# A change to a kernel

A Trainium2 kernel in raw Bass. Each change is traced through the code before it is run; then its result is given, and at the end why.

## The inputs

From the reference program:

~~~python
kernel_name = 'mk_decoder_preln_d1_seqx_r8_863f4c'
~~~

The reference program's inputs, by name, type and shape:

~~~text
x: float32 [64, 64, 128]
ctx_1024: float32 [64, 64, 128]
L0_attn_W_in: float32 [256, 128]
L0_attn_b_in: float32 [256]
L0_attn_W_s: float32 [128, 128]
L0_attn_b_s: float32 [128]
L0_attn_W_o: float32 [128, 128]
L0_attn_b_o: float32 [128]
L0_ffn_router_w: float32 [7, 128]
L0_ffn_routing_bias: float32 [7]
L0_ffn_sw1: float32 [352, 128]
L0_ffn_sw2: float32 [128, 352]
L0_ffn_sw3: float32 [352, 128]
L0_ffn_ew1: float32 [7, 352, 128]
L0_ffn_ew2: float32 [7, 128, 352]
L0_ffn_ew3: float32 [7, 352, 128]
~~~

## The kernel

This version passes the check below. Parts that the changes do not touch are left out, as marked.

~~~python
from contextlib import ExitStack
import numpy as np
import concourse.bass as bass
from concourse import mybir
F32 = mybir.dt.float32
F32R = mybir.dt.float32r
BF16 = mybir.dt.bfloat16
I32 = mybir.dt.int32
U32 = mybir.dt.uint32
ALU = mybir.AluOpType
ACT = mybir.ActivationFunctionType
AX_X = mybir.AxisListType.X
P = 128
NSEQ, T, D = 64, 64, 128
TOK = NSEQ * T
NT = TOK // P
CT = 4
NC = NT // CT
CW = CT * P
NE = 7
SH = NE
HID = 352
KC = 3
KW = [128, 128, HID - 256]
NS = (TOK - NE) // P + NE
NB4 = (NS + 2) // 4
ROW = D + 2
GT = 8
NG = NT // GT
CAP = TOK + P
TABLE = NE * CAP + (NS - NT) * P
EPS = 1e-5
BIG = 1e30
class Track:
    def __init__(self, sem):
        self.sem, self.n = sem, 0
    def __call__(self, ins, by=1):
        self.n += by
        ins.then_inc(self.sem, by)
        return (self.sem, self.n)
def after(eng, *marks):
    for m in marks:
        if m is not None:
            eng.wait_ge(m[0], m[1])
def program(nc, x, ctx, ctxT, w_gT, w_v, b_in, w_sT, b_s, w_oT, b_o, router, r_bias, w13, w2, out):
    pe, dve, act, pool, sp = nc.tensor, nc.vector, nc.scalar, nc.gpsimd, nc.sync
    stack = ExitStack()
    with stack:
        def sem(name):
            return stack.enter_context(nc.semaphore(name))
        def sb(name, shape, dt=F32, at=stack, side=None):
            return at.enter_context(nc.sbuf_tensor(name, shape, dt, side=side))
        pe_done, dve_done, act_done, pool_done = (Track(sem(n)) for n in ("pe_done", "dve_done", "act_done", "pool_done"))
        bank = [stack.enter_context(nc.psum_tensor(f"bank{i}", [P, 512], F32)) for i in range(8)]
        def load(eng, dst, src, name):
            s = sem(name)
            eng.dma_start(dst, src).then_inc(s, 16)
            return (s, 16)
        def rows(ap):
            return ap.rearrange("b t d -> (b t) d").rearrange("(n p) d -> p n d", p=P)
        dist = nc.dram_tensor("dist", [NSEQ, T, T], F32, kind="Internal").ap()
        routed = nc.dram_tensor("routed", [TABLE, ROW], F32, kind="Internal").ap()
        xr = sb("xr", [P, NT, D])
# ... lines 64 to 69 left out
        ident = sb("ident", [P, P])
# ... lines 71 to 76 left out
        BNR = 4
# ... lines 78 to 82 left out
        cn = sb("cn", [P, NT, D])
        middle = sb("middle", [P, NT])
        reach = sb("reach", [P, NT])
        def fetch_table(func):
            act_done(act.activation(scratch[:, :], ident[0:1, 0:1], func))
            after(act, (act_done.sem, act_done.n))
# ... lines 89 to 118 left out
        Q = NSEQ
        HT2 = T // 2
        RR = 4
        near = sb("near", [P, HT2, T], at=early, side="right")
        dd = sb("dd", [P, HT2, T], at=early, side="right")
        R = sb("R", [P, RR, T + 1])
        even = sb("even", [P, T], BF16)
        odd = sb("odd", [P, T], BF16)
        W = sb("W", [P, HT2 + 1])
        swap = sb("swap", [P, P])
        both = sb("both", [P, Q], BF16)
        crossing = sb("crossing", [P, T])
        mirror = sb("mirror", [P, 7])
        apart = sb("apart", [P, Q], BF16)
# ... lines 133 to 142 left out
        def moments(k, c, src_ready):
            g = len(bn_read) % BNR
            after(dve, src_ready, bn_read[-BNR] if len(bn_read) >= BNR else None)
            marks = [dve_done(dve.bn_stats(bn[:, g, t, :], xr[:, c * CT + t, :])) for t in range(CT)]
            for t in range(CT):
                after(dve, marks[t])
                m = dve_done(dve.bn_aggr(mvs[:, k, c * CT + t, :], bn[:, g, t, :]))
            bn_read.append(m)
            return m
        def rstd_of(k, c, m):
            s = slice(c * CT, (c + 1) * CT)
            after(dve, m)
            m = dve_done(dve.tensor_scalar(ve[:, k, s], mvs[:, k, s, 1], EPS, None, ALU.add))
            after(pool, m, m_half)
            return pool_done(pool.tensor_tensor(rstds[:, k, s], ve[:, k, s], half[:, s], ALU.pow))
        def ln_stats(k, c, src_ready):
            return rstd_of(k, c, moments(k, c, src_ready))
        def normalise(k, n, dst):
            return dve_done(dve.tensor_scalar(dst, xr[:, n, :], mvs[:, k, n, 0:1], rstds[:, k, n:n + 1], ALU.subtract, ALU.mult))
        with ExitStack() as st:
# ... lines 163 to 217 left out
            X_T, Z, SV, OUT, S_T, NORM, AB = bank[0:7]
            after(act, m_ident)
            fetch_table(ACT.Sigmoid)
            def keep_warm(count):
                for _ in range(count):
                    pe_done(pe.matmul(bank[7][:, :], warm[:, 0:P], warm[:, :], start=True, stop=True))
# ... lines 224 to 232 left out
            def fold_biases():
                after(act, m_w[3], m_w[4])
                act_done(act.mul(bias[:, 3:4], bias[:, 0:1], -1.0))
                m_nb = act_done(act.mul(bias[:, 4:5], bias[:, 2:3], -1.0))
                after(act, m_bin, m_nb)
                return act_done(act.activation(bias[:, 5:6], NORM[:, 0:1], ACT.Identity, bias=bias[:, 4:5], scale=-1.0))
# ... lines 239 to 242 left out
            SC = NSEQ // NC
            def fetch_distances(c, count=SC):
                sp.wait_ge(s_dist[c % 2], (c // 2 + 1) * 16)
                for u in range(2):
                    sp.dma_start(near[u * Q + c * SC:u * Q + c * SC + count, :, :],
                                 dist[c * SC:c * SC + count, u * HT2:(u + 1) * HT2, :]).then_inc(s_near, 16)
            def old(name, c):
                return hist.get((name, c))
            def mark(name, c, m):
                hist[(name, c)] = m
                return m
            def need(name, c):
                assert c < 0 or (name, c) in hist, (name, c)
                return hist.get((name, c))
            def span(c):
                return slice(c * CT, (c + 1) * CT)
            def stats_in(c):
                mark("mom0", c, moments(0, c, x_in[c]))
            def variance_in(c):
                mark("rstd", c, rstd_of(0, c, need("mom0", c)))
# ... lines 263 to 276 left out
            def gates_of(c):
                gate_of(c)
                value_of(c)
            def gate_of(c):
                b = c % 2
                after(pe, need("xnT", c), m_w[0], need("keep", c - 1))
                mark("Zp", c, pe_done(pe.matmul(Z[:, :], w_g[:, :], xnT[:, b, :], start=True, stop=True)))
            def value_of(c):
                b = c % 2
                after(pe, need("xnT", c), m_fold, need("tanh", c - 1))
                mark("SVp", c, pe_done(pe.matmul(SV[:, :], w_sv[:, :], xnT[:, b, :], start=True, stop=True)))
            def squash(c):
                squash_gate(c)
                squash_value(c)
            def squash_gate(c):
                b = c % 2
                after(act, need("Zp", c), need("scan", c - 2), m_bias)
                mark("keep", c, act_done(act.activation(keep[:, b, :], Z[:, :], ACT.Sigmoid, bias=bias[:, 3:4], scale=-1.0)))
            def squash_value(c):
                b = c % 2
                after(act, need("SVp", c))
                mark("tanh", c, act_done(act.activation(sv[:, b, :], SV[:, :], ACT.Tanh, bias=bias[:, 5:6], scale=-1.0)))
            def squares(c):
                b = c % 2
                after(act, cn_in[c], need("sq", c - 2))
                for t in range(CT):
                    m = act_done(act.activation(sq[:, b, t, :], cn[:, c * CT + t, :], ACT.Square, accum_out=norms[:, c, 1, t:t + 1]))
                mark("sq", c, m)
            def values(c):
                b = c % 2
                after(dve, need("keep", c), need("tanh", c))
                mark("gv", c, dve_done(dve.scalar_tensor_tensor(gv[:, b, :], keep[:, b, :], 1.0, sv[:, b, :], ALU.subtract, ALU.mult)))
            def scan_states(c):
                b = c % 2
                after(dve, need("gv", c))
                m = dve_done(dve.memset(keep[:, b, 0:CW:T], 0.0))
                after(dve, m, need("OUTp", c - 2))
                mark("scan", c, dve_done(dve.tensor_tensor_scan(h[:, b, :], keep[:, b, :], gv[:, b, :], 0.0, ALU.mult, ALU.add)))
            def project(c):
                b = c % 2
                o = OUT if c < NC - 1 else SV
                after(pe, m_bo2, need("x1", c - 1) if c < NC - 1 else need("tanh", c))
                pe_done(pe.matmul(o[:, :], one_r[:, :], bo_2[:, None, :].to_broadcast([P, CT, D]), start=True, stop=False, skip_group_check=True))
                after(pe, need("scan", c), m_w[5])
                for t in range(CT):
                    m = pe_done(pe.matmul(o[:, t * D:(t + 1) * D], h[:, b, t * P:(t + 1) * P], w_o[:, :], start=False, stop=True, skip_group_check=True))
                mark("OUTp", c, m)
            def joined(c):
                s = span(c)
                o = OUT if c < NC - 1 else SV
                after(dve, need("OUTp", c), need("xadd", c))
                mark("x1", c, dve_done(dve.tensor_tensor(xr[:, s, :], o[:, :].rearrange("p (t d) -> p t d", d=D), xr[:, s, :], ALU.add)))
            def state_stats(c):
                mark("mom1", c, moments(1, c, need("x1", c)))
# ... lines 331 to 346 left out
            def state_normed(c):
                b = c % 2
                own = 1 if c < NC - 2 else CT
                after(dve, need("rstd1", c), need("sTt", c - 2))
                for t in range(own):
                    mark("sn_dve", c, mark(("sn", t), c, normalise(1, c * CT + t, sn[:, b, t, :])))
                if own < CT:
                    after(act, need("shift1", c), need("sTt", c - 2))
                    for t in range(own, CT):
                        n = c * CT + t
                        mark("sn", c, act_done(act.activation(sn[:, b, t, :], xr[:, n, :], ACT.Identity, bias=shift1[:, b, t:t + 1], scale=rstds[:, 1, n:n + 1])))
            def state_turned(c):
                b = c % 2
                after(pe, need("sn_dve", c), need("sn", c) if c < NC - 2 else None, need("sT", c - 1))
                for t in range(CT):
                    m = pe_done(pe.transpose(S_T[:, t * P:(t + 1) * P], sn[:, b, t, :], ident[:, :]))
                m_t = mark("sTt", c, m)
                after(pe, need("halves", c), need("normT", c - 1), m_bias)
                m_nt = mark("normt", c, pe_done(pe.transpose(NORM[:, 0:P], halves[:, b, :].bitcast(F32), ident[:, :])))
                after(act, m_t, need("ABp", c - 2))
                mark("sT", c, act_done(act.mul(sT[:, b, :], S_T[:, :], -2.0)))
                after(act, m_nt)
                mark("normT", c, act_done(act.copy(normT[:, b, :], NORM[:, 0:P])))
            def last_turned():
                c, b = NC - 1, (NC - 1) % 2
                after(pe, need("sT", c - 1), need("x1", c - 1))
                for part in range(2):
                    o = (S_T, OUT)[part]
                    for t in range(2 * part, 2 * part + 2):
                        pe.wait_ge(*need(("sn", t), c))
                        m = pe_done(pe.transpose(o[:, t % 2 * P:(t % 2 + 1) * P], sn[:, b, t, :], ident[:, :]))
                    if part == 0:
                        after(pe, need("halves", c), need("normT", c - 1))
                        m_nt = mark("normt", c, pe_done(pe.transpose(NORM[:, 0:P], halves[:, b, :].bitcast(F32), ident[:, :])))
                    after(act, m, need("ABp", c - 2))
                    mark("sT", c, mark(("sT", part), c, act_done(act.mul(sT[:, b, 2 * part * P:2 * (part + 1) * P], o[:, 0:2 * P], -2.0))))
                    if part == 0:
                        after(act, m_nt)
                        mark("normT", c, act_done(act.copy(normT[:, b, :], NORM[:, 0:P])))
            def last_product():
                c, b = NC - 1, (NC - 1) % 2
                after(pe, m_pick, cT_in[c], need("xnT", c), need("keep", c))
                for part in range(2):
                    o = (X_T, Z)[part]
                    pe.wait_ge(*need(("sT", part), c))
                    for t in range(2 * part, 2 * part + 2):
                        a = slice(t * P, (t + 1) * P)
                        pe_done(pe.matmul(o[:, a], cT[:, c * CW + t * P:c * CW + (t + 1) * P], sT[:, b, a], start=True, stop=False, skip_group_check=True))
                        pe.wait_ge(*need("normT", c))
                        pe_done(pe.matmul(o[:, a], pick_r[:, 0, t, :], normT[:, b, :], start=False, stop=False, skip_group_check=True))
                        mark(("ABt", t), c, pe_done(pe.matmul(o[:, a], normT[:, b, :], pick_r[:, 1, t, :], start=False, stop=True, skip_group_check=True)))
            def product(c):
                b = c % 2
                after(pe, need("sT", c), need("normT", c), m_pick, cT_in[c], need("d2", c - 1))
                for t in range(CT):
                    a = slice(t * P, (t + 1) * P)
                    pe_done(pe.matmul(AB[:, a], cT[:, c * CW + t * P:c * CW + (t + 1) * P], sT[:, b, a], start=True, stop=False, skip_group_check=True))
                    pe_done(pe.matmul(AB[:, a], pick_r[:, 0, t, :], normT[:, b, :], start=False, stop=False, skip_group_check=True))
                    mark("ABp", c, pe_done(pe.matmul(AB[:, a], normT[:, b, :], pick_r[:, 1, t, :], start=False, stop=True, skip_group_check=True)))
            def evict(c):
                b = c % 2
                after(act, need("ABp", c))
                if c >= 2:
                    act.wait_ge(s_dist[b], c // 2 * 16)
                for q in range(2):
                    r = slice(q * T, (q + 1) * T)
                    m = mark("d2", c, act_done(act.activation(d2[r, b, :, :], AB[r, :].rearrange("p (t j) -> p t j", t=CT)[:, :, r], ACT.Relu)))
                if c:
                    fetch_distances(c - 1)
                after(sp, m)
                sp.dma_start(dist_rows[:, c * CT:(c + 1) * CT, :], d2[:, b, :, :]).then_inc(s_dist[b], 16)
            def evict_last_two():
# ... lines 419 to 421 left out
                for q in range(2):
                    r = slice(q * T, (q + 1) * T)
                    m = mark("d2", c, dve_done(dve.tensor_scalar(d2[r, b, :, :], AB[r, :].rearrange("p (t j) -> p t j", t=CT)[:, :, r], 0.0, None, ALU.max)))
                fetch_distances(c - 1)
# ... lines 426 to 429 left out
                for part in range(2):
                    o, two = (X_T, Z)[part], slice(2 * part, 2 * part + 2)
                    after(dve, need(("ABt", 2 * part + 1), c))
                    for q in range(2):
                        r = slice(q * T, (q + 1) * T)
                        left = o[r, :].rearrange("p (t j) -> p t j", t=CT)[:, two, r]
                        m = dve_done(dve.tensor_scalar(d2[r, b, two, :], left, 0.0, None, ALU.max))
# ... lines 437 to 457 left out
            after(act, m_one, m_bo)
            act_done(act.copy(one_r[:, :], one[:, :]))
            m_bohi = act_done(act.copy(bo_hi[:, :], bo[:, :]))
            squares(0)
            gates_of(1)
# ... lines 463 to 468 left out
            after(dve, m)
            m = dve_done(dve.tensor_scalar(bo_lo[:, :], bo_lo[:, :], ident[:, 1:2], None, ALU.mult))
            after(dve, m)
            m_bo2 = dve_done(dve.scalar_tensor_tensor(bo_2[:, :], bo_hi[:, :].bitcast(F32), ident[:, 0:1], bo_lo[:, :], ALU.mult, ALU.add))
            squares(1)
            for c in range(NC - 2):
# ... lines 475 to 488 left out
                if c == 0:
                    after(act, m_pick)
                    m_pick = act_done(act.copy(pick_r[:, :, :, :], pick[:, :, :, None].to_broadcast([P, 2, CT, P])))
                else:
                    state_turned(c - 1)
# ... lines 494 to 532 left out
        m1 = pool_done(pool.iota(prio_i[:, :], [[-1, NE]], base=NE, channel_multiplier=0))
        m2 = pool_done(pool.iota(i128_i[:, :], [[P, NT]], base=0, channel_multiplier=0))
        after(pool, m1)
        pool_done(pool.tensor_copy(prio[:, :], prio_i[:, :]))
# ... lines 537 to 558 left out
        m_tri = pool_done(pool.memset(fill[:, ROW - 1:ROW].bitcast(I32), 1 << 20))
        pool_done(pool.tensor_copy(swap[:, 0:Q], ident[:, Q:P]))
        pool_done(pool.tensor_copy(swap[:, Q:P], ident[:, 0:Q]))
        pool_done(pool.tensor_tensor(both[:, :], ident[:, 0:Q], ident[:, Q:P], ALU.add))
        m = pool_done(pool.tensor_scalar(crossing[:, :], iota_f[:, 0:T], 2.0, 1.0, ALU.mult, ALU.add))
        after(pool, m)
        m = pool_done(pool.tensor_scalar(crossing[Q:P, :], iota_f[Q:P, 0:T], -2.0, 2.0 * T - 1.0, ALU.mult, ALU.add))
        for k, (start, far) in enumerate(((1.0, -1.0), (0.0, 2.0 * T))):
            after(pool, m)
            m = pool_done(pool.memset(mirror[:, k:k + 1], start))
            after(pool, m)
            m = pool_done(pool.memset(mirror[Q:P, k:k + 1], far))
        after(pool, m)
        m = pool_done(pool.memset(mirror[:, 2:3], 0.5))
        after(pool, m)
        m = pool_done(pool.memset(mirror[:, 3:4], -0.5))
        for a in (1, 3):
            after(pool, m)
            m = pool_done(pool.memset(mirror[a * HT2:(a + 1) * HT2, 2:3], -0.5))
        for a in (1, 2, 3):
            after(pool, m)
            m = pool_done(pool.memset(mirror[a * HT2:(a + 1) * HT2, 3:4], (2 * T if a == 3 else T) - 0.5))
        after(pool, m)
        pool_done(pool.tensor_scalar(mirror[:, 4:5], mirror[:, 2:3], -0.5, None, ALU.mult))
        pool_done(pool.tensor_scalar(mirror[:, 5:6], mirror[:, 3:4], -1.0, None, ALU.mult))
        pool_done(pool.tensor_scalar(mirror[:, 6:7], mirror[:, 2:3], 0.5, None, ALU.mult))
        pool_done(pool.tensor_scalar(apart[:, :], both[:, :], -1.0, None, ALU.mult))
        pool_done(pool.tensor_copy(one_b[:, :], ident[:, :]))
        pool_done(pool.tensor_scalar(less_b[:, :], ident[:, :], -1.0, None, ALU.mult))
        pool_done(pool.memset(even_pad[:, 0:1], 0.0))
        m_mirror = pool_done(pool.tensor_copy(even_pad[:, 1:], even[:, :]))
        after(pool, m_mirror)
        loan = sb("loan", [P, NT, D])
        w13_hi = sb("w13_hi", [P, NE, 2 * HID], F32R)
        w13_lo = sb("w13_lo", [P, NE, 2 * HID], F32R)
        sh_hi = sb("sh_hi", [P, 2 * HID], F32R)
        sh_lo = sb("sh_lo", [P, 2 * HID], F32R)
        with ExitStack() as st:
            ROWS = [slice(0, 7), slice(7, 14), slice(14, 21), slice(21, 28), slice(28, 32)]
# ... lines 598 to 601 left out
            F = sb("F", [P, HT2, T + 1], BF16, at=st)
# ... lines 603 to 609 left out
            Wd = sb("Wd", [P, 2, 2, T], BF16, at=st)
            act_done(act.mul(minus_r[:, :], ident[:, :], -1.0))
            fetch_table(ACT.Sqrt)
            blocks = [slice(0, 2), slice(2, 6), slice(6, 14), slice(14, 32)]
            for e in (pe, dve, act, pool):
                after(e, *stage1_end)
# ... lines 616 to 622 left out
            for r in blocks:
                a = slice(r.start * T, r.stop * T)
                act_done(act.activation(ahead[0][:, a], ahead[1][:, a], ACT.Sqrt))
                m_dd.append(act_done(act.activation(back[0][:, a], back[1][:, ::-1][:, a], ACT.Sqrt)))
            after(sp, m_tri, m_dd[-1])
            m_rb = load(sp, rb[:, :], r_bias.rearrange("(a e) -> a e", a=1).broadcast_to([P, NE]), "l_rb")
            spare = routed[NE * CAP:, :].rearrange("(k p) r -> p k r", p=P)
            m_spare = load(sp, spare, fill[:, None, :].to_broadcast([P, NS - NT, ROW]), "spare_out")
            row_dd = [next((m_dd[k] for k, r in enumerate(blocks) if r.start == i), None) for i in range(HT2)]
            def keep_busy(count):
                for _ in range(count):
                    pe_done(pe.matmul(bank[5][:, :], warm[:, 0:P], warm[:, :], start=True, stop=True))
# ... lines 635 to 637 left out
            LOW, STOP, STEP = bank[2:5], bank[0:2], bank[6:8]
            weights = {}
            def pieces(flats, wide, loads):
                cuts = [slice(a, min(a + CW, loads[1] * wide)) for a in range(0, loads[1] * wide, CW)]
                return [tuple(f[:, a] for f in flats) + (loads[0][a.start // wide], loads[0][(a.stop - 1) // wide]) for a in cuts]
            PIECES = pieces((raw_flat, hi_flat, lo_flat), 2 * HID, (m_w13, NE))
            PIECES += pieces((w13_sh, sh_hi, sh_lo), 2 * HID, ({0: m_w13[SH]}, 1))
            def rest_bank(k):
                return LOW[k % len(LOW)][:, 0:PIECES[k][0].shape[1]]
            def high_part(k):
                raw, hi, lo, m1, m2 = PIECES[k]
                after(act, m1, m2)
                weights["hi", k] = act_done(act.copy(hi, raw))
                o = rest_bank(k)
                after(pe, m1, m2, weights.get(("lo", k - len(LOW))))
                pe_done(pe.matmul(o, ident[:, :], raw, start=True, stop=False))
                pe.wait_ge(*weights["hi", k])
                weights["rest", k] = pe_done(pe.matmul(o, minus_r[:, :], hi, start=False, stop=True))
            def low_part(k):
                act.wait_ge(*weights["rest", k])
                weights["lo", k] = act_done(act.copy(PIECES[k][2], rest_bank(k)))
            def gates(k):
                r = ROWS[k]
                after(act, m_nl[r.stop - 1], m_pads)
                m_gate[k] = act_done(act.mul(gate2[:, r, 1:], nl[:, r, :], 2.0 * T))
            def stops(k):
                r = ROWS[k]
                n = r.stop - r.start
                o = STOP[k % 2][:, 0:n * (T + 1)]
                after(pe, m_pads, m_mirror, m_F.get(k - 2))
                pe_done(pe.matmul(o, one_b[:, :], even_pad[:, None, :].to_broadcast([P, n, T + 1]), start=True, stop=False))
                after(pe, m_up[r.stop - 1])
                m_stop[k] = pe_done(pe.matmul(o, one_b[:, :], yu[:, r, :].rearrange("q i j -> q (i j)"), start=False, stop=True))
            def spread(k):
                r = ROWS[k]
                n = r.stop - r.start
                after(dve, m_stop[k], m_gate[k])
                flat = [a[:, r, :].rearrange("q i j -> q (i j)") for a in (F, gate2)]
                m_F[k] = dve_done(dve.tensor_tensor_scan(*flat, STOP[k % 2][:, 0:n * (T + 1)], 0.0, ALU.max, ALU.min))
            def step_by_tensor(k):
                r = ROWS[k]
                n = r.stop - r.start
                o = STEP[k % 2][:, 0:n * T]
                after(pe, m_F[k], m_dF.get(k - 2))
                pe_done(pe.matmul(o, one_b[:, :], F[:, r, 1:], start=True, stop=False))
                m = pe_done(pe.matmul(o, less_b[:, :], F[:, r, 0:T], start=False, stop=True))
                after(act, m)
                m_dF[k] = act_done(act.copy(dF[:, r, :].rearrange("q i j -> q (i j)"), o))
            def step_by_vector(k):
                r = ROWS[k]
                after(dve, m_F[k])
                m_dF[k] = dve_done(dve.tensor_tensor(dF[:, r, :], F[:, r, 1:], F[:, r, 0:T], ALU.subtract))
            gates_at = {r.stop: k for k, r in enumerate(ROWS)}
            stops_at = {r.stop: k for k, r in enumerate(ROWS) if r.stop < HT2}
            spread_at = {r.stop + 3: k for k, r in enumerate(ROWS) if r.stop < HT2}
            after(dve, m_pads, m_early)
            m_row = None
            SW, WT = bank[1], bank[0]
            split_at = {8: 0, 10: 1, 12: 2, 15: 3, 17: 4, 19: 5, 22: 6}
            first = len(split_at)
            step_at = {r.stop + 5: k for k, r in enumerate(ROWS) if r.stop + 5 <= HT2}
            for i in range(HT2 + 1):
                before, here = R[:, i % RR, :], R[:, (i + 1) % RR, :]
# ... lines 701 to 728 left out
                if i in step_at:
                    step_by_tensor(step_at[i])
            last = R[:, HT2 % RR, :]
            after(pe, m_row, m_mirror, m_F[len(ROWS) - 2])
            m_sw = pe_done(pe.matmul(SW[:, 0:T + 1], swap[:, :], last, start=True, stop=True))
            stops(len(ROWS) - 1)
            step_by_tensor(len(ROWS) - 2)
            after(dve, m_sw)
            m_turned = dve_done(dve.tensor_copy(meet[:, :], SW[:, T:0:-1]))
            after(dve, m_turned)
            m_meet = dve_done(dve.tensor_tensor(meet[:, :], meet[:, :], SW[:, T - 1::-1], ALU.min))
            after(dve, m_meet)
            m_total = dve_done(dve.tensor_tensor(total[:, :], last[:, 1:], meet[:, :], ALU.add))
            spread(len(ROWS) - 1)
            step_by_vector(len(ROWS) - 1)
            after(dve, m_total)
            m_least = dve_done(dve.tensor_reduce(least[:, :], total[:, :], AX_X, ALU.min))
            after(dve, m_least, m_mirror)
            m_slot = dve_done(dve.scalar_tensor_tensor(slot[:, :], total[:, :], least[:, :], crossing[:, :], ALU.is_le, ALU.mult))
            after(dve, m_slot)
            m_best = dve_done(dve.tensor_reduce(best[:, :], slot[:, :], AX_X, ALU.max))
            after(dve, m_best)
            m = dve_done(dve.tensor_scalar(W[:, HT2:HT2 + 1], best[:, :], mirror[:, 0:1], mirror[:, 1:2], ALU.mult, ALU.add))
            row_block = {r.stop - 1: k for k, r in enumerate(ROWS)}
            for i in range(HT2 - 1, 0, -1):
                after(dve, m, m_dF[row_block[i]] if i in row_block else None)
                m = dve_done(dve.scalar_tensor_tensor(junk[:, :], odd[:, :], W[:, i + 1:i + 2], dF[:, i, :], ALU.is_le, ALU.mult,
                                                      accum_out=W[:, i:i + 1]))
                if i % 2 == 0:
                    k = first + (HT2 - 2 - i) // 2
                    if k < len(PIECES):
                        high_part(k)
                    if first < k <= len(PIECES):
                        low_part(k - 1)
                if i == 16:
                    after(pe, m)
                    keep_busy(16)
            after(dve, m, m_wd)
            for k in range(2):
                dve_done(dve.tensor_copy(Wd[0:Q, k, :, 0:HT2], W[0:Q, None, k:k + HT2].to_broadcast([Q, 2, HT2])))
            for k in range(2):
                turned = W[Q:P, ::-1][:, k:k + HT2]
                m = dve_done(dve.tensor_copy(Wd[Q:P, k, :, HT2:T], turned[:, None, :].to_broadcast([Q, 2, HT2])))
            after(pe, m)
            lines = [Wd[:, k, :, :].rearrange("q a i -> q (a i)") for k in range(2)]
            pe_done(pe.matmul(WT[:, 0:Q], lines[0], both[:, :], start=True, stop=False))
            m_sum = pe_done(pe.matmul(WT[:, 0:Q], lines[1], both[:, :], start=False, stop=True))
            pe_done(pe.matmul(SW[:, 0:Q], lines[0], apart[:, :], start=True, stop=False))
            m_paths = pe_done(pe.matmul(SW[:, 0:Q], lines[1], both[:, :], start=False, stop=True))
            keep_busy(8)
            sums, gaps = (a[:, 0:Q].rearrange("p (n h) -> p n h", h=2) for a in (WT, SW))
            after(dve, m_sum)
            for h2 in range(2):
                r = slice(h2 * T, (h2 + 1) * T)
                m_mid = dve_done(dve.tensor_scalar(middle[r, :], sums[r, :, h2], mirror[r, 4:5], mirror[r, 5:6], ALU.mult, ALU.add))
            stage2_end = [m_paths] + [(t.sem, t.n) for t in (dve_done, act_done, pool_done)]
            after(dve, m_paths)
            for h2 in range(2):
                r = slice(h2 * T, (h2 + 1) * T)
                m_reach = dve_done(dve.tensor_scalar(reach[r, :], gaps[r, :, h2], mirror[r, 6:7], 0.125, ALU.mult, ALU.add))
        class Region:
            def __init__(self, a):
                self.flat, self.at = a[:, :, :].rearrange("p n d -> p (n d)"), 0
            def take(self, *shape, parts=P):
                n = int(np.prod(shape))
                a = self.flat[0:parts, self.at:self.at + n]
                self.at += n
                assert self.at <= NT * D
                names = " ".join("abc"[:len(shape)])
                return a.rearrange(f"p ({names}) -> p {names}", **dict(zip(names.split(), shape))) if len(shape) > 1 else a
        room = Region(loan)
        g = room.take(2, CW)
        y = room.take(4, D)
        lg, th, oh, key, t1 = (room.take(GT, NE) for _ in range(5))
        pm, km, first, sc, inv = (room.take(GT) for _ in range(5))
        total_e, cnt, te, ends = (room.take(NE) for _ in range(4))
        lt = room.take(NE, NT)
        ekc, skc = (room.take(NS, NE, parts=1) for _ in range(2))
        ekf, ekr, started_at = (room.take(NS, parts=1) for _ in range(3))
        mk = sb("mk", [P, 2, CT, P])
        early.close()
        xT = sb("xT", [P, TOK])
        pay = sb("pay", [P, NT, ROW])
        shift = sb("shift", [P, NT])
        xT_hi = sb("xT_hi", [P, 2, CW], F32R)
        xT_lo = sb("xT_lo", [P, 2, CW], F32R)
        XB = 12
        xs = sb("xs", [P, XB, ROW])
        h = sb("h_ffn", [P, 2, KC, CW])
        xs_hi = sb("xs_hi", [P, 2, P], F32R)
        xs_lo = sb("xs_lo", [P, 2, P], F32R)
        s_put, s_x3 = sem("s_put"), sem("x3_out")
        fetch_table(ACT.Silu)
        for e in (pe, dve, act, pool, sp):
            after(e, *stage2_end)
        m_id = pool_done(pool.iota(pay[:, :, ROW - 1:].bitcast(I32), [[P, NT], [1, 1]], base=0, channel_multiplier=1))
        ALIGN, X_T, RING, Y, ROUTE = bank[0], bank[2], (bank[3], bank[4], bank[5], bank[1]), bank[6], bank[7]
        NR = len(RING)
        RANK = ROUTE[:, 256:256 + NE * GT].rearrange("p (e n) -> p e n", n=GT)
        TOTAL = ROUTE[:, 384:384 + NE]
        OWN = 2
        def distance_to_middle(c):
            after(act, m_mid, m_iota, old("al", c - 2))
            for t in range(CT):
                mark(("abs", t), c, act_done(act.activation(mk[:, c % 2, t, :], iota_f[:, :], ACT.Abs,
                                                            bias=middle[:, c * CT + t:c * CT + t + 1])))
        def mask(c):
            dve.wait_ge(*m_reach)
            for t in range(CT):
                n = c * CT + t
                dve.wait_ge(*old(("abs", t), c))
                mark(("mask", t), c, dve_done(dve.tensor_scalar(mk[:, c % 2, t, :], mk[:, c % 2, t, :], reach[:, n:n + 1], None, ALU.is_le)))
        def align(c):
            after(pe, old("x2", c - 1))
            for t in range(CT):
                pe.wait_ge(*old(("mask", t), c))
                m = pe_done(pe.matmul(ALIGN[:, t * D:(t + 1) * D], mk[:, c % 2, t, :], cn[:, c * CT + t, :], start=True, stop=True))
            mark("al", c, m)
        def add_aligned(c):
            s = slice(c * CT, (c + 1) * CT)
            dve.wait_ge(*old("al", c))
            m = mark("x2", c, dve_done(dve.tensor_tensor(xr[:, s, :], ALIGN[:, :].rearrange("p (t d) -> p t d", d=D), xr[:, s, :], ALU.add)))
            m = mark("rstd", c, ln_stats(2, c, m))
            if c < OWN:
                return
            after(pool, m)
            m = pool_done(pool.tensor_tensor(shift[:, s], mvs[:, 2, s, 0], rstds[:, 2, s], ALU.mult))
            after(pool, m, m_minus)
            mark("shift", c, pool_done(pool.tensor_tensor(shift[:, s], shift[:, s], minus[:, s], ALU.mult)))
        def normed(c):
            if c < OWN:
                dve.wait_ge(*old("rstd", c))
                for t in range(CT):
                    m = normalise(2, c * CT + t, pay[:, c * CT + t, 0:D])
                mark("norm", c, m)
                return
            act.wait_ge(*old("shift", c))
            for t in range(CT):
                n = c * CT + t
                m = act_done(act.activation(pay[:, n, 0:D], xr[:, n, :], ACT.Identity, bias=shift[:, n:n + 1], scale=rstds[:, 2, n:n + 1]))
            mark("norm", c, m)
        def turned(c):
            after(pe, old("norm", c), old("xT", c - 1))
            for t in range(CT):
                m = pe_done(pe.transpose(X_T[:, t * P:(t + 1) * P], pay[:, c * CT + t, 0:D], ident[:, :]))
            mark("turned", c, m)
        def keep_turned(c):
            act.wait_ge(*old("turned", c))
            mark("xT", c, act_done(act.copy(xT[:, c * CW:(c + 1) * CW], X_T[:, :])))
        def three(o, left, right):
            (a_hi, a_lo), (b_hi, b_lo) = left, right
            pe.matmul(o, a_hi, b_hi, start=True, stop=False, skip_group_check=True)
            pe.matmul(o, a_hi, b_lo, start=False, stop=False, skip_group_check=True)
            return pe.matmul(o, a_lo, b_hi, start=False, stop=True, skip_group_check=True)
        def split_x(c):
            b, a = c % 2, slice(c * CW, (c + 1) * CW)
            after(act, old("xT", c), old("up", c - 2))
            m = mark("xT_hi", c, act_done(act.copy(xT_hi[:, b, :], xT[:, a])))
            after(dve, m)
            mark("xT_lo", c, dve_done(dve.tensor_tensor(xT_lo[:, b, :], xT[:, a], xT_hi[:, b, :].bitcast(F32), ALU.subtract)))
        def logits(c):
            after(pe, old("xT", c), m_rt, old("clip", c // 2 - 1) if c % 2 == 0 else old("pos", c // 2 - 1))
            for t in range(CT):
                k = (c % 2) * CT + t
                n = c * CT + t
                m = pe_done(pe.matmul(ROUTE[:, k * (NE + 1):(k + 1) * (NE + 1)], xT[:, n * P:(n + 1) * P], rt[:, :], start=True, stop=True))
            mark("logit", c, m)
        def chain(ins):
            m = dve_done(ins)
            after(dve, m)
            return m
        def over_e(a):
            return a[:, :, None].to_broadcast([P, GT, NE])
        def route(r):
            n = slice(r * GT, (r + 1) * GT)
            by_tile = picked[:, :, 1:].rearrange("p e n -> p n e")
            after(dve, old("logit", 2 * r + 1), m_rb, old("tanh", r - 1))
            lgp = ROUTE[:, 0:GT * (NE + 1)].rearrange("p (n e) -> p n e", e=NE + 1)[:, :, 0:NE]
            mark("clip", r, chain(dve.tensor_tensor(lg[:, :, :], lgp, rb[:, None, :].to_broadcast([P, GT, NE]), ALU.add)))
# ... lines 908 to 934 left out
            dve.wait_ge(*m_inv)
            mark("w", r, dve_done(dve.tensor_tensor(pay[:, n, D], pm[:, :], inv[:, :], ALU.mult)))
            mark("w_sh", r, dve_done(dve.tensor_scalar(w_sh[:, n], inv[:, :], 0.5, None, ALU.mult)))
            flat = [a[:, :, :].rearrange("p e n -> p (e n)") for a in (before_t, restart, picked)]
# ... lines 939 to 943 left out
            after(pe, m_scan, old("pos", r - 1))
            pe_done(pe.matmul(RANK, tri[:, :], picked[:, :, 1:], start=True, stop=False))
            m_rank = mark("rank", r, pe_done(pe.matmul(RANK, ones[:, :], before_t[:, :, 0:GT], start=False, stop=True)))
            yield
            dve.wait_ge(*m_rank)
# ... lines 949 to 952 left out
        def put_rows(count):
            for n in range(putting["next"], min(putting["next"] + count, NT)):
                if not old("pos", n // GT):
                    break
                after(pool, old("pos", n // GT), old("w", n // GT), old("norm", n // CT), m_id if n == 0 else None)
                pool.indirect_dma_start(routed, bass.IndirectOffsetOnAxis(ap=pos_i[:, n:n + 1], axis=0), pay[:, n, :], None,
                                        bounds_check=TABLE - 1).then_inc(s_put, 16)
                putting["next"] = n + 1
        free = {("ring", 3): m_reach}
        def down(o, pieces):
            for k, (hk, w) in enumerate(pieces):
                ins = pe.matmul(o, hk, w, start=(k == 0), stop=(k == KC - 1), skip_group_check=True)
            return ins
        def up(c, k):
            j, kw = c * KC + k, KW[k]
            b = c % 2
            xc = xT_hi[:, b, :], xT_lo[:, b, :]
            raw = xT[:, c * CW:(c + 1) * CW]
            a, u = (2 * j) % NR, (2 * j + 1) % NR
            wa = slice(k * P, k * P + kw)
            wu = slice(HID + k * P, HID + k * P + kw)
            if c == 0:
                after(pe, m_w13[SH], old("xT", c), free.get(("ring", a)))
                m_a = pe_done(pe.matmul(RING[a][0:kw, :], w13_sh[:, wa], raw, start=True, stop=True))
                after(pe, free.get(("ring", u)))
# ... lines 978 to 984 left out
            m_g = free[("ring", a)] = act_done(act.activation(g[0:kw, j % 2, :], RING[a][0:kw, :], ACT.Silu))
            return m_u, m_g
        def multiply(c, k, m_u, m_g):
            j, kw = c * KC + k, KW[k]
            u = (2 * j + 1) % NR
            after(dve, m_g, m_u, free.get(("h", c % 2)) if k == 0 else None)
            m = dve_done(dve.tensor_tensor(h[0:kw, c % 2, k, :], RING[u][0:kw, :], g[0:kw, j % 2, :], ALU.mult))
            free[("ring", u)] = free[("g", j % 2)] = m
            return m
        def down_all(c, m_h):
            after(pe, m_h, m_w2[SH], old("x3", c - 1))
            for t in range(CT):
                r = slice(t * P, (t + 1) * P)
                m = pe_done(down(Y[:, t * D:(t + 1) * D], [(h[0:KW[k], c % 2, k, r], w2_sb[0:KW[k], SH, k, :]) for k in range(KC)]))
            free[("h", c % 2)] = m
            return m
        def finish_x3(c, m_y):
            assert old("w_sh", c // 2)
            after(dve, m_y, old("w_sh", c // 2))
            for t in range(CT):
                n = c * CT + t
                m = dve_done(dve.scalar_tensor_tensor(xr[:, n, :], Y[:, t * D:(t + 1) * D], w_sh[:, n:n + 1], xr[:, n, :], ALU.mult, ALU.add))
            mark("x3", c, m)
        def store_x3(c):
            after(sp, old("x3", c))
            sp.dma_start(rows(out)[:, c * CT:(c + 1) * CT, :], xr[:, c * CT:(c + 1) * CT, :]).then_inc(s_x3, 16)
        def shared():
            for c in range(NC):
# ... lines 1013 to 1027 left out
                yield
                m_mid = multiply(c, 1, *last)
                yield
                last = up(c, 2)
# ... lines 1032 to 1035 left out
                yield
            finish_shared(m_mid, multiply(NC - 1, KC - 1, *last))
        s_x, s_xh, s_xT, s_a, s_u, s_g, s_h, s_t, s_hT, s_y, s_ys = (sem("tile_" + n) for n in
            ("x", "x_hi", "x_lo", "a", "u", "silu", "h", "turned", "hT", "y", "y_out"))
        s_xi = [sem(f"tile_in{k}") for k in range(XB)]
        s_o = [sem(f"tile_put{k}") for k in range(4)]
        X = [bank[7][:, CW - P:], bank[1][:, CW - P:]]
        def turn_x(s):
            pe.wait_ge(s_xi[s % XB], (s // XB + 1) * 16)
            pe.transpose(X[s % 2], xs[:, s % XB, 0:D], ident[:, :]).then_inc(s_x, 1)
        def high_x(s):
            act.wait_ge(s_x, s + 1)
            act.copy(xs_hi[:, s % 2, :], X[s % 2]).then_inc(s_xh, 1)
        def low_x(s):
            dve.wait_ge(s_xh, s + 1)
            dve.tensor_tensor(xs_lo[:, s % 2, :], X[s % 2], xs_hi[:, s % 2, :].bitcast(F32), ALU.subtract).then_inc(s_xT, 1)
        def finish_shared(m_mid, m_h):
            c, o = NC - 1, (Y, X_T, ALIGN, RING[1])
            after(pe, m_mid, m_w2[SH], old("x3", c - 1), old("xT", c), old("x2", c), free[("ring", 1)])
            for t in range(CT):
                r = slice(t * P, (t + 1) * P)
                for k in range(KC - 1):
                    pe.matmul(o[t][:, 0:D], h[0:KW[k], c % 2, k, r], w2_sb[0:KW[k], SH, k, :], start=(k == 0), stop=False, skip_group_check=True)
            after(pe, old("assigned", 0)[1])
            turn_x(0)
# ... lines 1061 to 1064 left out
            for t in order:
                r = slice(t * P, (t + 1) * P)
                m = mark(("y", t), c, pe_done(pe.matmul(o[t][:, 0:D], h[0:KW[k], c % 2, k, r], w2_sb[0:KW[k], SH, k, :], start=False, stop=True, skip_group_check=True)))
            free[("h", c % 2)] = m
            turn_x(1)
            high_x(1)
            dve.wait_ge(*old("w_sh", c // 2))
            for t in order:
                n = c * CT + t
                dve.wait_ge(*old(("y", t), c))
                m = mark(("x3", t), c, dve_done(dve.scalar_tensor_tensor(xr[:, n, :], o[t][:, 0:D], w_sh[:, n:n + 1], xr[:, n, :], ALU.mult, ALU.add)))
            mark("x3", c, m)
            low_x(1)
        def assign_tiles():
            after(pe, old("pos", NG - 1))
            m = pe_done(pe.matmul(TOTAL, ones[:, :], before_t[:, :, GT], start=True, stop=True))
            yield
            after(dve, m)
            m_end = chain(dve.tensor_copy(fill_at[:, 0:NE], TOTAL[0:1, :]))
            chain(dve.tensor_tensor(cnt[:, :], TOTAL, first_row[:, :], ALU.subtract))
            chain(dve.tensor_tensor(lt[:, :, :], i128[:, None, 0:NT].to_broadcast([P, NE, NT]), cnt[:, :, None].to_broadcast([P, NE, NT]), ALU.is_lt))
            chain(dve.tensor_reduce(te[:, :], lt[:, :, :], AX_X, ALU.add))
            chain(dve.tensor_tensor_scan(ends[:, :], onesf[:, 0:NE], te[:, :], 0.0, ALU.mult, ALU.add))
            chain(dve.tensor_tensor(ekc[:, :, :], ends[0:1, None, 0:NE].to_broadcast([1, NS, NE]),
                                    iota_f[0:1, 0:NS, None].to_broadcast([1, NS, NE]), ALU.is_le))
            yield
            chain(dve.tensor_reduce(ekr[:, :], ekc[:, :, :], AX_X, ALU.add))
            chain(dve.tensor_tensor(skc[:, :, :], ekc[:, :, :], te[0:1, None, 0:NE].to_broadcast([1, NS, NE]), ALU.mult))
            chain(dve.tensor_reduce(started_at[:, :], skc[:, :, :], AX_X, ALU.add))
            chain(dve.tensor_tensor(started_at[:, :], iota_f[0:1, 0:NS], started_at[:, :], ALU.subtract))
            chain(dve.scalar_tensor_tensor(started_at[:, :], ekr[:, :], float(CAP // P), started_at[:, :], ALU.mult, ALU.add))
            m_rows = chain(dve.tensor_scalar(rows_at[:, 0:NS], started_at[:, :], float(P), None, ALU.mult))
            yield
            chain(dve.tensor_reduce(ekf[:, :], ekc[:, :, 0:NE - 1], AX_X, ALU.add))
            chain(dve.tensor_scalar(up_at[:, 0:NS], ekf[:, :], float(2 * HID), None, ALU.mult))
            m_ek = chain(dve.tensor_scalar(down_at[:, 2:NS + 2], ekf[:, :], float(KC * D), None, ALU.mult))
            mark("assigned", 0, (m_end, m_rows, m_ek))
        def advance(gens):
            return [gen for gen in gens if next(gen, "end") != "end"]
        expert, routing, parts = shared(), {}, iter((1, 2, 1) * NC)
        def due():
            next(expert)
        def third():
            for _ in range(next(parts)):
                next(expert)
        def step(r):
            if 0 <= r < NG:
                next(routing[r], None)
        distance_to_middle(0)
        distance_to_middle(1)
        mask(0)
        align(0)
        add_aligned(0)
        mask(1)
        keep_busy(8)
        distance_to_middle(2)
        align(1)
        normed(0)
        add_aligned(1)
        mask(2)
        keep_busy(4)
        turned(0)
        keep_turned(0)
        distance_to_middle(3)
        normed(1)
        due()
        third()
        due()
        third()
        align(2)
        add_aligned(2)
        mask(3)
        turned(1)
        keep_turned(1)
        distance_to_middle(4)
        logits(0)
        due()
        third()
        align(3)
        logits(1)
        for turn in range(3, NC + 1):
            r, fresh = (turn - 3) // 2, turn % 2 == 1
            if turn < NC:
                add_aligned(turn)
            due()
            if turn + 1 < NC:
                mask(turn + 1)
            if fresh:
                routing[r] = route(r)
            step(r)
            put_rows(4)
            normed(turn - 1)
            if fresh:
                step(r)
            third()
            if turn + 2 < NC:
                distance_to_middle(turn + 2)
            if fresh:
                step(r)
            turned(turn - 1)
            keep_turned(turn - 1)
            if turn + 1 < NC:
                align(turn + 1)
            if fresh:
                step(r)
            due()
            third()
            logits(turn - 1)
# ... lines 1173 to 1186 left out
        step(last)
        put_rows(NT)
        assign = assign_tiles()
        due()
# ... lines 1191 to 1199 left out
        A, U, Y, HT = (bank[3], bank[0]), (bank[4], bank[5]), (bank[7], bank[1]), (bank[6], bank[2])
# ... lines 1201 to 1203 left out
        def sp_tiles():
# ... lines 1205 to 1213 left out
            for c in range(4, NC - 2):
                store_x3(c)
            sp.wait_ge(s_put, NT * 16)
            after(sp, m_rows, m_spare, *((s_end[e], 16) for e in range(NE)))
            for s in range(NS):
# ... lines 1219 to 1226 left out
        def pe_tiles():
# ... lines 1228 to 1230 left out
            for s in range(NS + 2):
# ... lines 1232 to 1261 left out
                if 1 <= s <= NS:
# ... lines 1263 to 1265 left out
                    for q in range(KC):
                        m = pe.transpose(HT[j][0:KW[q], q * P:(q + 1) * P], g[:, j, q * P:q * P + KW[q]], ident[:, :])
                    m.then_inc(s_t, 1)
        def act_tiles():
            for s in range(NS + 1):
# ... lines 1271 to 1281 left out
                if s >= 1:
                    act.wait_ge(s_t, s)
                    if s >= 3:
                        act.wait_ge(s_y, s - 2)
                    act.copy(h[:, j, 0:2, 0:P], HT[j][:, 0:2 * P].rearrange("p (k t) -> p k t", k=2))
                    act.copy(h[0:KW[2], j, 2, 0:P], HT[j][0:KW[2], 2 * P:3 * P]).then_inc(s_hT, 1)
        def dve_tiles():
            for s in range(NS + 2):
# ... lines 1290 to 1303 left out
        def pool_tiles():
            pool.wait_ge(s_x3, NC * 16)
            for s in range(NS):
                pool.wait_ge(s_ys, s + 1)
                pool.indirect_dma_start(out_rows, bass.IndirectOffsetOnAxis(ap=xs[:, s % XB, ROW - 1:ROW].bitcast(U32), axis=0),
                                        y[:, s % 4, :], None, bounds_check=TOK - 1, oob_is_err=False,
                                          compute_op=ALU.add).then_inc(s_o[s % 4], 16)
        after(pe, m_ek, *m_w2.values(), *(free[("ring", i)] for i in range(NR)), free[("h", 0)], free[("h", 1)])
# ... lines 1312 to 1318 left out
_OUTS = [((64, 64, 128), "float32")]
def kernel(**inputs):
# ... lines 1321 to 1339 left out
    }
    nc = _bacc.Bacc("TRN2", target_bir_lowering=False, num_devices=1)
    arrays, args = {}, []
    for name, a in args_np.items():
        a = _np.ascontiguousarray(a)
        arrays[f"in_{name}"] = a
        args.append(nc.dram_tensor(f"in_{name}", a.shape, _mybir.dt.from_np(a.dtype), kind="ExternalInput").ap())
    args.append(nc.dram_tensor("out_0", (64, 64, 128), _mybir.dt.float32, kind="ExternalOutput").ap())
    program(nc, *args)
    r = _run(nc, [arrays], core_ids=[0])
    return r.results[0]["out_0"]
~~~

## The check

Each version is built for the chip and then run in the instruction-level simulator with its race detector on. The run must end, and the outputs must be finite and agree with the reference within bounds. A version can fail by a data race, a semaphore race, a deadlock, NaN or inf, wrong values, a read of memory that it has not written, or a refusal by the build. The simulator fills memory that was never written with NaN and refuses most reads of bytes that still belong to an earlier tile.

## Change 1, to the kernel above

~~~diff
--- before.py
+++ after.py
@@ -771,21 +771,20 @@
                 m = dve_done(dve.tensor_copy(Wd[Q:P, k, :, HT2:T], turned[:, None, :].to_broadcast([Q, 2, HT2])))
             after(pe, m)
             lines = [Wd[:, k, :, :].rearrange("q a i -> q (a i)") for k in range(2)]
-            pe_done(pe.matmul(WT[:, 0:Q], lines[0], both[:, :], start=True, stop=False))
-            m_sum = pe_done(pe.matmul(WT[:, 0:Q], lines[1], both[:, :], start=False, stop=True))
-            pe_done(pe.matmul(SW[:, 0:Q], lines[0], apart[:, :], start=True, stop=False))
-            m_paths = pe_done(pe.matmul(SW[:, 0:Q], lines[1], both[:, :], start=False, stop=True))
+            def paired(o, firsts):
+                for h2 in range(2):
+                    r = slice(h2 * T, (h2 + 1) * T)
+                    pe_done(pe.matmul(o[r, 0:NT], lines[0][:, r], firsts[:, h2::2], start=True, stop=False))
+                    m = pe_done(pe.matmul(o[r, 0:NT], lines[1][:, r], both[:, h2::2], start=False, stop=True))
+                return m
+            m_sum = paired(WT, both)
+            m_paths = paired(SW, apart)
             keep_busy(8)
-            sums, gaps = (a[:, 0:Q].rearrange("p (n h) -> p n h", h=2) for a in (WT, SW))
             after(dve, m_sum)
-            for h2 in range(2):
-                r = slice(h2 * T, (h2 + 1) * T)
-                m_mid = dve_done(dve.tensor_scalar(middle[r, :], sums[r, :, h2], mirror[r, 4:5], mirror[r, 5:6], ALU.mult, ALU.add))
+            m_mid = dve_done(dve.tensor_scalar(middle[:, :], WT[:, 0:NT], mirror[:, 4:5], mirror[:, 5:6], ALU.mult, ALU.add))
             stage2_end = [m_paths] + [(t.sem, t.n) for t in (dve_done, act_done, pool_done)]
             after(dve, m_paths)
-            for h2 in range(2):
-                r = slice(h2 * T, (h2 + 1) * T)
-                m_reach = dve_done(dve.tensor_scalar(reach[r, :], gaps[r, :, h2], mirror[r, 6:7], 0.125, ALU.mult, ALU.add))
+            m_reach = dve_done(dve.tensor_scalar(reach[:, :], SW[:, 0:NT], mirror[:, 6:7], 0.125, ALU.mult, ALU.add))
         class Region:
             def __init__(self, a):
                 self.flat, self.at = a[:, :, :].rearrange("p n d -> p (n d)"), 0
@@ -859,7 +858,7 @@
             if c < OWN:
                 dve.wait_ge(*old("rstd", c))
                 for t in range(CT):
-                    m = normalise(2, c * CT + t, pay[:, c * CT + t, 0:D])
+                    m = mark(("norm", t), c, normalise(2, c * CT + t, pay[:, c * CT + t, 0:D]))
                 mark("norm", c, m)
                 return
             act.wait_ge(*old("shift", c))
@@ -1110,11 +1109,40 @@
         def step(r):
             if 0 <= r < NG:
                 next(routing[r], None)
+        HALF = (ALIGN, X_T, Y), (slice(0, CT // 2), slice(CT // 2, CT))
+        def first_align():
+            for t in range(CT):
+                pe.wait_ge(*old(("mask", t), 0))
+                o = HALF[0][t // 2]
+                m = pe_done(pe.matmul(o[:, t * D:(t + 1) * D], mk[:, 0, t, :], cn[:, t, :], start=True, stop=True))
+                if t % 2 == 1:
+                    mark(("al", t // 2), 0, m)
+            mark("al", 0, m)
+        def first_add():
+            for k, s in enumerate(HALF[1]):
+                dve.wait_ge(*old(("al", k), 0))
+                o = HALF[0][k].rearrange("p (t d) -> p t d", d=D)
+                m = dve_done(dve.tensor_tensor(xr[:, s, :], o[:, s, :], xr[:, s, :], ALU.add))
+            mark("x2", 0, m)
+            mark("rstd", 0, ln_stats(2, 0, m))
+        def first_turned():
+            pe.wait_ge(*old("x2", 0))
+            for t in range(CT):
+                pe.wait_ge(*old(("norm", t), 0))
+                m = pe_done(pe.transpose(HALF[0][1 + t // 2][:, t * P:(t + 1) * P], pay[:, t, 0:D], ident[:, :]))
+                if t % 2 == 1:
+                    mark(("turned", t // 2), 0, m)
+        def keep_first_turned():
+            for k in range(2):
+                a = slice(k * 2 * P, (k + 1) * 2 * P)
+                act.wait_ge(*old(("turned", k), 0))
+                m = act_done(act.copy(xT[:, a], HALF[0][1 + k][:, a]))
+            mark("xT", 0, m)
         distance_to_middle(0)
         distance_to_middle(1)
         mask(0)
-        align(0)
-        add_aligned(0)
+        first_align()
+        first_add()
         mask(1)
         keep_busy(8)
         distance_to_middle(2)
@@ -1123,8 +1151,8 @@
         add_aligned(1)
         mask(2)
         keep_busy(4)
-        turned(0)
-        keep_turned(0)
+        first_turned()
+        keep_first_turned()
         distance_to_middle(3)
         normed(1)
         due()
~~~

### Trace

1. The diff, hunk by hunk.
 - Hunk 1: four full matmuls into WT (bank 0) and SW (bank 1), columns 0:64, become eight. Each writes 64 partitions by 32 columns. The four half-partition `tensor_scalar` become two over all 128 partitions. `sums` and `gaps` go.
 - Hunk 2: `normed` for c < OWN also records `("norm", t)`.
 - Hunk 3: adds `HALF = (ALIGN, X_T, Y)` (banks 0, 2, 6) with tile slices 0:2 and 2:4, plus `first_align`, `first_add`, `first_turned` and `keep_first_turned`. The calls `align(0)` and `add_aligned(0)` are replaced.
 - Hunk 4: `turned(0)` and `keep_turned(0)` are replaced.

2. Hunk 1, values. The old `sums[r, :, h2]` is WT[r, h2::2], the product of `lines[k][:, r]` with columns h2, h2+2, ... of `both`. In the new code, h2=0 gives r=0:64 with `both[:, 0::2]` (32 columns), and h2=1 gives r=64:128 with `both[:, 1::2]`. NT=32 and Q=64, so 32 outputs land in `o[r, 0:NT]`, with column n holding the old 2n+h2. For SW the first operand is `apart` and the second is `both`, as before. `middle` and `reach` are [128, 32], so the shapes agree and the values are equal.

3. Hunk 1, legality. The stationary slice is [128, 64] bf16 and the moving one is [128, 32] bf16 with step 2. Both start at partition 0 and contract 128 rows. The output begins at partition 0 or 64. The Trainium skill's TensorE page takes the column tile from the output's start partition, and 64 is allowed. Does the second `start=True` in the bank wipe the first group's bits? The PSUM page has the clear cover only the quadrants written: h2=0 writes quadrants 0–1 and h2=1 writes quadrants 2–3. The first group has also ended with `stop=True` by then, so the sums stand either way.

4. Hunk 1, ordering. `after(pe, m)` precedes all eight matmuls, where m is the last DVE write of Wd. That count also covers the earlier DVE reads of bank 0 (`spread(4)` on STOP[0]) and of SW. `m_sum` is the fourth matmul's count; matmuls complete in program order by the TensorE page, so it covers both halves. DVE then reads bank 0 while PE writes banks 1 and 5: disjoint. `m_reach` comes after `m_paths`. The `dve_done` count in `stage2_end` is taken after `m_mid`, so bank 0 is free when PE passes `stage2_end`. Bank 1's read is held by `free = {("ring", 3): m_reach}`. The scalars `mirror[:, 4:7]` were written by Pool before `m_mirror`, which DVE waited on before `m_slot`. Closed.

5. Hunk 2. `mark` returns its mark, so m keeps its meaning. The key `(("norm", t), c)` differs from `("norm", c)`. It is set only for c < 2 and read only for c = 0.

6. Hunk 3, bindings. When `HALF` is built, `ALIGN, X_T, RING, Y, ROUTE = bank[0], bank[2], ...` holds with Y = bank 6. The later `A, U, Y, HT = ...` does not change the tuple. `HALF[0][k].rearrange(...)` is called on the bank itself, while printed lines elsewhere index first. Is that accepted? The programming model shows `tensor.rearrange(...)` directly on a tensor, which supports it; nothing printed refuses it.

7. `first_align`. t=0 and 1 write ALIGN[:, 0:128] and ALIGN[:, 128:256]; t=2 and 3 write X_T[:, 256:384] and X_T[:, 384:512]. Each waits `("mask", t)`, made by the preceding `mask(0)`. Could bank 2 still be read by ScalarE as LOW[0]? `low_part` reads it through `act_done`, whose count is in `stage2_end`, and PE waits on that. Marks: `("al", 0)` after t=1, `("al", 1)` after t=3, and `"al"` at the end. `distance_to_middle(2)` reuses mk slot 0 after `old("al", 0)`, the key ("al", 0), which is the t=3 count; the half's key is (("al", 0), 0). No collision.

8. `first_add`. k=0 reads ALIGN tiles 0:2 once t=1 is done, while PE may be writing bank 2: different banks. k=1 reads X_T tiles 2:4, which are columns 256:512, exactly what was written. The results go to xr tiles 0:2 and 2:4, and c=0 means tiles 0:4. Does `ln_stats(2, 0, m)` see the first half? `moments` waits on m, the second add's count on the same `dve_done`; a wait to that value requires both increments. `bn_read` advances once, as before. c=0 < OWN returned without `shift` in the old code too. Closed.

9. The ALIGN successor. `align(1)` waits `old("x2", 0)`, the second add's mark, so both reads have ended before PE rewrites bank 0.

10. `first_turned`. It waits `x2` for chunk 0, so DVE has finished reading X_T before t=0 writes X_T[:, 0:128]; t=1 writes X_T[:, 128:256]. t=2 and 3 write Y[:, 256:512], bank 6. Its previous user was STEP[0], read by ScalarE in `step_by_tensor`, covered by `stage2_end`. `normed(0)` runs earlier in the emission and sets all four marks. Each transpose waits for its own `pay` tile.

11. `keep_first_turned`. k=0 copies X_T[:, 0:256] to xT[:, 0:256] after t=1; PE may then be writing bank 6, not bank 2. k=1 copies Y[:, 256:512] to xT[:, 256:512] after t=3. The `"xT"` mark is the second copy's count.
 - `turned(1)` waits `old("xT", 0)` before bank 2.
 - Does `down_all(0)`, which writes bank 6, wait for the k=1 read? It names only m_h, m_w2 and x3(-1). However, `up(0, k)` on the same PE queue waits `old("xT", c)` before its first matmul, and m_h depends on it. Closed.
 - `logits(0)` waits on the same mark.

12. Deadlock walk.
 - PE: `first_align`, keep_busy(8), `align(1)`, keep_busy(4), `first_turned`.
 - DVE: `mask(0)`, `first_add`, moments(0), `mask(1)`, `normed(0)`, `add_aligned(1)`, `mask(2)`.
 - ACT: distances 0, 1, 2, then `keep_first_turned`, then distance 3.
 - DVE's wait on `al` needs only mask(0); `align(1)` needs x2(0) and mask(1); `first_turned` needs `normed(0)`, which needs Pool's rstd. ACT's distance 3 waits al(1), ahead of `first_turned` on PE. No cycle.

13. Left out: parts of `route`, `shared` and `finish_shared`. The printed lines of `finish_shared` wait on `x2`, `x3` and `xT` of the last chunk for banks 0, 2 and 6, untouched here.

14. Weighing. No fault is found. The riskiest new access is the use of bank 6 for chunk 0's transposes ahead of `down_all(0)`; `after(pe, m_w13[SH], old("xT", c), ...)` in `up` closes it. The half-partition matmuls agree with the column-tile and zero-region rules. The remaining doubt is whether the builder takes the direct `rearrange` and the 64-column outputs. The forecast is a pass.

Verdict before the run: it passes the check (chance of passing: 88 in 100).

### Result

The version passed the check. It also gave the right result on a Trainium2 chip.

## Why change 1 passed

A near version failed with a data race:

~~~text
PsumBankConflict: PSUM bank conflict (core 0): PE WRITE(bank0) and the earlier DVE READ(bank0) both use PSUM bank 0, partitions 0-31, and nothing orders them: the earlier instruction is DVE instruction #433 and engine PE is only synchronized with DVE instructions through #431.
Prior Instruction I-2229 : DVE TensorTensor wait:S[pe_done]>=372 out=[dt.float32@xr_set+512:[[4096, 128], [1, 512]]] in=[dt.float32@bank0_set:[[512, 128], [1, 512]], dt.float32@xr_set+512:[[4096, 128], [1, 512]]] op=AluOpType.add  update:S[dve_done]++1
[cut]
~~~

From that version to this one:

~~~diff
--- before.py
+++ after.py
@@ -1110,5 +1110,5 @@
             if 0 <= r < NG:
                 next(routing[r], None)
-        HALF = (ALIGN, X_T), (slice(0, CT // 2), slice(CT // 2, CT))
+        HALF = (ALIGN, X_T, Y), (slice(0, CT // 2), slice(CT // 2, CT))
         def first_align():
             for t in range(CT):
@@ -1130,5 +1130,5 @@
             for t in range(CT):
                 pe.wait_ge(*old(("norm", t), 0))
-                m = pe_done(pe.transpose(HALF[0][1 - t // 2][:, t * P:(t + 1) * P], pay[:, t, 0:D], ident[:, :]))
+                m = pe_done(pe.transpose(HALF[0][1 + t // 2][:, t * P:(t + 1) * P], pay[:, t, 0:D], ident[:, :]))
                 if t % 2 == 1:
                     mark(("turned", t // 2), 0, m)
@@ -1137,5 +1137,5 @@
                 a = slice(k * 2 * P, (k + 1) * 2 * P)
                 act.wait_ge(*old(("turned", k), 0))
-                m = act_done(act.copy(xT[:, a], HALF[0][1 - k][:, a]))
+                m = act_done(act.copy(xT[:, a], HALF[0][1 + k][:, a]))
             mark("xT", 0, m)
         distance_to_middle(0)
~~~

The weakest place is where chunk 0's transposes t=2 and 3 land. On PE, `first_turned()` follows `align(1)`. On DVE, `normed(0)` comes before `add_aligned(1)`, which reads all of ALIGN, bank 0. `first_turned` waits only for `old("x2", 0)` and `old(("norm", t), 0)`, and both precede that read.

In the near version `HALF[0][1 - t // 2]` sends t=2 to ALIGN. The message names the DVE add with output `xr_set+512` (chunk 1: 4 tiles of 128) reading bank 0 as #433, with PE synchronized only through #431. That fits the four `normalise` instructions just before the add, so the cut PE write is likely the t=2 transpose, which waited for the third.

Here `HALF = (ALIGN, X_T, Y)` and `1 + t // 2` send t=2 and 3 to bank 6, which `align(1)` and `add_aligned(1)` never touch. STEP[0]'s earlier ScalarE read of bank 6 is covered by `stage2_end`. X_T's DVE read is covered by x2(0). Before `down_all(0)` can rewrite bank 6, `up(0, k)` waits `old("xT", c)` on the same queue.

The deciding rule is the Trainium skill's PSUM page: two engines on one bank and quadrant must be ordered. The message applies it.

The trace in hindsight. The forecast was right. Steps 10 and 11 decided it: bank 6's earlier reader is covered by `stage2_end` and its next writer by `old("xT", c)` in `up`. Step 9 looked at ALIGN's next writer but not at `add_aligned(1)` still reading it during `first_turned`, the near version's fault.

Step 13 is false in "wait on `x2`, `x3` and `xT` of the last chunk": the printed wait is `old("x3", c - 1)`, chunk 6 of 0 to 7. Step 14 is false in "64-column outputs": `o[r, 0:NT]` is 64 partitions by 32 columns.

The pass settles the doubts over `HALF[0][k].rearrange` and the half-partition matmuls. Step 13 rested partly on left-out lines.

To carry over. When transposes are moved into a borrowed PSUM bank, list every read of that bank by another engine emitted between the instruction that the borrower's last wait names and the borrower's write, including the next chunk's read, and check that a wait covers each one.
